# A change to a kernel

A Trainium2 kernel in raw Bass. Each change is traced through the code before it is run; then its result is given, and at the end why.

## The inputs

The reference program's inputs, by name, type and shape:

~~~text
L0_attn_x: float32 [1, 1024, 256]
L0_attn_Wq: float32 [16, 256, 16]
L0_attn_bq: float32 [16, 16]
L0_attn_Wk: float32 [16, 256, 16]
L0_attn_bk: float32 [16, 16]
L0_attn_Wv: float32 [16, 256, 16]
L0_attn_bv: float32 [16, 16]
L0_attn_Wo: float32 [256, 256]
L0_attn_bo: float32 [256]
L0_ffn_router_w: float32 [32, 256]
L0_ffn_router_b: float32 [32]
L0_ffn_gate_w: float32 [32, 192, 256]
L0_ffn_up_w: float32 [32, 192, 256]
L0_ffn_down_w: float32 [32, 256, 192]
L0_ffn_shared_gate_w: float32 [192, 256]
L0_ffn_shared_up_w: float32 [192, 256]
L0_ffn_shared_down_w: float32 [256, 192]
L1_attn_wq: float32 [256, 256]
L1_attn_wk: float32 [256, 256]
L1_attn_wv: float32 [256, 256]
L1_attn_wo: float32 [256, 256]
L1_ffn_w_norm: float32 [256]
L1_ffn_w_router: float32 [256, 32]
L1_ffn_w_gate: float32 [32, 256, 176]
L1_ffn_w_up: float32 [32, 256, 176]
L1_ffn_w_down: float32 [32, 176, 256]
L1_ffn_sw_gate: float32 [256, 704]
L1_ffn_sw_up: float32 [256, 704]
L1_ffn_sw_down: float32 [704, 256]
L1_ffn_w_shared_gate: float32 [256, 1]
~~~

## The kernel

This version passes the check below. Parts that the changes do not touch are left out, as marked.

~~~python
import numpy as np
import concourse.bass as bass
from concourse import mybir
from contextlib import ExitStack
F32 = mybir.dt.float32
BF16 = mybir.dt.bfloat16
I32 = mybir.dt.int32
U32 = mybir.dt.uint32
ALU = mybir.AluOpType
ACT = mybir.ActivationFunctionType
AX = mybir.AxisListType
P = 128
T = 1024
NT = T // P
D = 256
# ... lines 16 to 20 left out
CH = 512
NC = T // CH
TPC = CH // P
# ... lines 24 to 26 left out
LN_EPS = 1e-5
RMS_EPS = 1e-6
# ... lines 29 to 32 left out
Q_PARTS = (0, 0, 0, 1, 1, 1, 2)
K_PARTS = (0, 1, 2, 0, 1, 2, 0)
# ... lines 35 to 49 left out
SHARED_AT = (0, NC * (SFULL[0] + 1))
# ... lines 51 to 101 left out
CHUNK_UNITS = [sum(u[1] < TPC * (c + 1) for u in MAX_UNITS) for c in range(NC)]
# ... lines 103 to 136 left out
        if st >= HEAD_START:
            out.append(("weigh", st - HEAD_START))
        out += more
    return out
SCHEDULE = schedule()
REAR = (("turn", NPH - 1, 0), ("yT", 1, 0), ("yT", 1, 1), ("proj", 1, 0), ("proj", 1, 1), ("fT", 1, 0), ("fT", 1, 1),
        ("logits", 1, 0))
UNITS = [x for x in SCHEDULE if x[0] not in ("score", "weigh")] + list(REAR)
UNIT_NO = {x: n for n, x in enumerate(UNITS)}
def emptier(x):
    if x[0] == "rows":
        return "maxT"
    return "turn_act" if x in (("yT", 1, 0), ("fT", 1, 0)) else "unit_out"
EMPTIED = [(emptier(x), sum(emptier(z) == emptier(x) for z in UNITS[:n + 1])) for n, x in enumerate(UNITS)]
DIAGONAL = [b >= TPC * c for _, _, c, b in STEPS]
def masked_steps(st):
    return sum(DIAGONAL[:st + 1])
NORMS = (("attention0a", TPC), ("attention0b", TPC), ("experts0b", 2), ("attention1", TPC), ("experts1b", TPC), ("sum1", NT))
NORMED = {name: sum(t for _, t in NORMS[:n]) for n, (name, _) in enumerate(NORMS)}
DVE_NORMS = (("experts0a", TPC), ("experts0b", 2), ("attention1", TPC))
# ... lines 157 to 162 stand in the diff
def shared_bank(L, i):
    if L == 0:
        return i % 2 + 4
    return (i + 1) % 2 + 6 if i < TPC else i % 2
UP_ORDER = (tuple(range(NC * (SFULL[0] + 1))), (0, 1, 2, 3, 5, 4) + tuple(range(6, NC * (SFULL[1] + 1))))
UP_POS = tuple({u: q for q, u in enumerate(o)} for o in UP_ORDER)
def up_bank(L, u, x):
    q = UP_POS[L][u]
    return (4, 6, 7, 2)[q] + x * (1, 0, -4, 0)[q] if L == 0 else 4 + 2 * (q % 2) + x
def turned(tag):
    return KD * TURNS.index(tag)
class Chain:
    def __init__(self, eng, sem):
        self.eng, self.sem, self.n = eng, sem, 0
    def step(self, ins):
        self.n += 1
        ins.then_inc(self.sem, 1)
    def wait(self, back=0):
        self.eng.wait_ge(self.sem, self.n - back)
    def until(self, n):
# ... lines 183 to 186 left out
def build(nc, a, out):
    ctx = ExitStack()
    with ctx:
        sems = {}
        def S(name):
            if name not in sems:
                sems[name] = ctx.enter_context(nc.semaphore(name))
            return sems[name]
        def left(L, m, j, part):
            who, those = ("pool", POOL_PARTS) if (m, j) in POOL_PARTS else ("dve", DVE_PARTS)
            return S(f"left{part}_{who}"), len(those) * L + those.index((m, j)) + 1
# ... lines 198 to 207 left out
        def sb(name, shape, dt=F32):
            return ctx.enter_context(nc.sbuf_tensor(name, shape, dt))
# ... lines 210 to 218 left out
        before = sb("before", [P, P], BF16)
        ones = sb("ones", [P, P], BF16)
        stats = sb("stats", [P, NT, 6])
        mv = sb("mv", [P, NT, 2])
        rstd = sb("rstd", [P, NT])
        shift = sb("shift", [P, NT])
        owed = sb("owed", [P, NT])
        msq = sb("msq", [P, NT])
        rs_half = sb("rs_half", [P, NT])
        rs_sq = sb("rs_sq", [P, NT])
# ... lines 229 to 241 left out
        QA = sb("QA", [P, H, T], BF16)
        KA = sb("KA", [P, H, T], BF16)
# ... lines 244 to 274 left out
        def rowsT(L, i):
            return rowsT_all[:, :, i * P:(i + 1) * P] if L == 0 else rowsT_ring[:, i % RING, :, :]
        diags = (parts_k[:, :, :].rearrange("p r t -> p (r t)").bitcast(F32), X[:, 3072:3584])
        def gate_diag(x, k):
            n = (K * x + k) * P
            return diags[0][:, n:n + P] if x < PARTS else diags[1][:, k * P:(k + 1) * P]
        eact = X[:, 2048:3072].rearrange("p (r n) -> p r n", r=RING)
        esilu = X[:, 3072:4096].rearrange("p (r n) -> p r n", r=RING)
        ssilu = X[:, 3072:4096].rearrange("p (r n) -> p r n", r=2)
        shout = X[:, 4096:6144].rearrange("p (t n) -> p t n", t=NT)
        Vall = V[:, :, :, :].rearrange("p a b c -> p (a b c)")
        sums = [[t.rearrange("p (t n) -> p t n", t=NT) for t in (Vall[:, 2048:4096], X[:, 8192:10240], Vall[:, 0:2048], last)]
                for last in (hb[:, :, :].rearrange("p t n -> p (t n)"), X[:, 6144:8192])]
        onehot = X[:, 8192:9216].rearrange("p (t k e) -> p t k e", t=NT, k=K)
        prod = X[:, 9216:10240].rearrange("p (t k e) -> p t k e", t=NT, k=K)
        Vf = V[:, :, :, :].rearrange("p a b c -> p (a b c)")
        w_ex = KAf[:, 0:ROW_RING * EW].rearrange("p (r n) -> p r n", r=ROW_RING)
        w_rest = X[:, 6144:6144 + ROW_RING // 2 * D].rearrange("p (r n) -> p r n", r=ROW_RING // 2)
        rows = Vf[:, 0:ROW_RING * D].rearrange("p (r n) -> p r n", r=ROW_RING)
        at_place = Vf[:, 0:2048].bitcast(BF16).rearrange("p (t k n) -> p t k n", t=NT, k=K)
        token_parts = Vf[:, 2048:2048 + NT * K * NROWT].bitcast(BF16).rearrange("p (t k a n) -> p t k a n", t=NT, k=K, a=2)
# ... lines 296 to 301 stand in the diff
        spare_row = sb("spare_row", [P, TILES[0]])
        token_less = X[:, 7168:7168 + TILES[0]]
        filler = X[:, 7232:7232 + TILES[0]]
        token_rows_i = X[:, 7424:7424 + TILES[0]].bitcast(I32)
        iota_e = sb("iota_e", [P, E])
        iota_t = sb("iota_t", [P, TILES[0]])
        iota_p = sb("iota_p", [P, P], BF16)
        seg = X[:, 1024:1280].rearrange("p (a n) -> p a n", a=4)
        seg_of = X[0:E, 1280:1536].rearrange("p (a n) -> p a n", a=4)
        ones_f = X[:, 1536:1664]
        list_q = X[:, 1664:1664 + QR]
        row_at = X[:, 1792:1856]
        window_q = X[:, 1856:1920]
        in_seg = X[:, 1920:1984]
        upto_c = X[0:E, 1984:1984 + E]
        seg_row = X[:, 7616:7680]
        seg_at = X[0:1, 7680:7744].bitcast(I32)
        used = X[0:1, 7824:7888]
        used_f = X[0:1, 7888:7888 + OUT_RING]
        used_rows = X[0:1, 7892:7892 + OUT_RING].bitcast(I32)
        in_window = X[:, 7904:8160].rearrange("p (j n) -> p j n", j=QW)
# ... lines 323 to 356 left out
        def _(sp):
            xt = a["x"].rearrange("(t p) d -> p t d", p=P)
            for n in range(NC):
# ... lines 360 to 366 left out
            def row_of(dst, name, sem):
                n = dst.shape[1]
                sp.dma_start(dst[:, :], a[name].rearrange("(o n) -> o n", o=1).broadcast_to([P, n])).then_inc(sem, 16)
# ... lines 370 to 385 left out
            for L in range(2):
# ... lines 387 to 394 left out
                for m in range(KD):
                    for e in range(2):
                        g = 2 * m + e
                        for j, part in COPY_ORDER[m]:
                            dst, those = ((QA, Q_PARTS), (KA, K_PARTS))[j]
# ... lines 400 to 403 left out
                            for r in range(NPROD):
                                if those[r] == part:
                                    sp.dma_start(dst[r:KQ:NPROD, HG * g:HG * (g + 1), :],
# ... lines 407 to 470 left out
                for i in range(NTILE[L]):
                    if L == 0 and i == W_FIRST:
                        sp.wait_ge(S(f"rows_{W_FIRST - 1}"), 16)
                    if L == 1 and i == ROW_RING:
                        for n in range(NC):
# ... lines 476 to 482 left out
                    for x in range(OUT_RING):
                        sp.wait_ge(S(f"written_{x}"), those[x])
                for k, dst in enumerate(sums[L]):
                    if L == 1:
                        for x in range(OUT_RING):
                            g = E0[L] + NTILE[L] - K + k - x
                            sp.wait_ge(S(f"written_{g % OUT_RING}"), 16 * uses(g, OUT_RING))
                    for n in range(NC if k == K - 1 else 1):
                        w = NT // (NC if k == K - 1 else 1)
                        sp.dma_start(dst[:, n * w:(n + 1) * w, :],
                                     outs[L][k * T + n * w * P:k * T + (n + 1) * w * P, :].rearrange("(t p) d -> p t d", p=P))\
                          .then_inc(S(f"sum_in_{k}_{n}"), 16)
            for t0, t1 in OUT_TILES:
                sp.wait_ge(S("final"), t1)
                sp.dma_start(out.rearrange("(t p) d -> p t d", p=P)[:, t0:t1, :], xres[:, t0:t1, :]).then_inc(S("out"), 16)
            sp.wait_ge(S("out"), 16 * len(OUT_TILES))
        @block.gpsimd
        def _(pool):
            ch = Chain(pool, S("pool_own"))
            ch.step(pool.memset(empty[:, :], 0.0))
# ... lines 503 to 508 stand in the diff
            for t in (before, ones):
                ch.step(pool.memset(t[:, :], 1.0))
            ch.step(pool.memset(upto[:, :, :], 1.0))
            ch.step(pool.memset(minus, -float(E)))
            ch.step(pool.iota(iota_e[:, :], pattern=[[-1, E]], base=0, channel_multiplier=0,
                              allow_small_or_imprecise_dtypes=True))
            ch.step(pool.iota(iota_t[:, :], pattern=[[1, TILES[0]]], base=0, channel_multiplier=0,
                              allow_small_or_imprecise_dtypes=True))
            ch.step(pool.iota(iota_p[:, :], pattern=[[1, P]], base=0, channel_multiplier=0,
                              allow_small_or_imprecise_dtypes=True))
            ch.wait()
            pool.memset(empty[:, 0:1], 0.0).then_inc(S("empty"), 1)
            ch.step(pool.memset(row_limit[0:SPARE, :], 0.0))
            ch.step(pool.iota(spare_row[0:SPARE, :], pattern=[[SPARE, TILES[0]]], base=0, channel_multiplier=1,
                              allow_small_or_imprecise_dtypes=True))
            for t in (identf, identb):
                ch.step(pool.affine_select(out=t[:, :], in_=t[:, :], compare_op=ALU.not_equal, fill=1.0,
                                           base=0, pattern=[[-1, P]], channel_multiplier=1))
            ch.step(pool.affine_select(out=mask_q[:, :], in_=mask_q[:, :], compare_op=ALU.is_ge, fill=-BIG,
                                       base=0, pattern=[[-1, P]], channel_multiplier=1))
            ch.step(pool.affine_select(out=before[:, :], in_=before[:, :], compare_op=ALU.is_ge, fill=0.0,
                                       base=-1, pattern=[[1, P]], channel_multiplier=-1))
            for x in range(2):
                ch.step(pool.affine_select(out=upto[:, x, :], in_=upto[:, x, :], compare_op=ALU.is_ge, fill=0.0,
                                           base=x - 1, pattern=[[1, E]], channel_multiplier=-1))
            for j in range(QW):
                ch.link(pool.iota(q_no[QR * j:QR * (j + 1), :], pattern=[[0, 1]], base=j, channel_multiplier=QW,
                                  allow_small_or_imprecise_dtypes=True))
# ... lines 537 to 542 stand in the diff
                if L == 0:
                    ch.link(pool.memset(V[:, :, :, DH + 1:], 0.0))
                    pool.memset(V[:, :, :, DH:DH + 1], 1.0).then_inc(S("v_pad"), 1)
                else:
                    pool.wait_ge(*left(1, 0, 1, 2))
                    for j in range(2):
                        pool.wait_ge(S("qk_sb1"), (2 + j + 1) * NC)
                        ch.step(pool.tensor_tensor(by_rows(cos_late), qkf(1, j), by_rows(cos_t[:, :]), ALU.mult))
                        pool.wait_ge(S("swapped"), j + 1)
                        ch.link(pool.tensor_tensor(by_rows(swapped_late[:, j, :]), by_rows(swapped_late[:, j, :]),
                                                   by_rows(sin_t[:, :]), ALU.mult))
                        pool.tensor_tensor(qkf(1, j), by_rows(cos_late), by_rows(swapped_late[:, j, :]), ALU.add)\
                            .then_inc(S("roped"), 1)
                        pool.wait_ge(S("roped"), 2 + j + 1)
                for j in range(2):
                    take_part(pool, L, 1, j, 1)
                for st, (_, _, c, b) in enumerate(STEPS):
                    if L == 0 and st == PHASE_AT[4]:
                        pool.wait_ge(S("qa_rows0_3"), 16 * 2 * NPROD)
                        pool.memset(bias_parts, 0.0).then_inc(S("bias_parts"), 1)
                    if not DIAGONAL[st]:
                        continue
                    if st in (2, 3):
                        take_part(pool, L, 1, st - 2, 2)
                    off = b * P - c * CH
                    block_p = probs[:, st % PB, :, off:off + P]
                    pool.wait_ge(S(f"exp{L}"), 2 * st + 2)
# ... lines 570 to 575 stand in the diff
                    pool.wait_ge(S("zero_rest"), 1)
                pool.memset(acts[L][HALF:P, f * T:(f + 1) * T], 0.0).then_inc(S("zero_rest"), 1)
                pool.memset(w_sdn[HALF:P, f, :], 0.0).then_inc(S("zero_rest"), 1)
                for x in range(2):
                    no = HALF * (1 - x)
                    pool.memset(eact[no:no + HALF, x::2, P:2 * P], 0.0).then_inc(S("zero_rest"), 1)
                def rows_in(i):
                    g = NROWT * L + i
                    if i >= ROW_RING:
                        pool.wait_ge(S("e_tr"), g - ROW_RING + 1)
                    pool.indirect_dma_start(
                        out=rows[:, g % ROW_RING, :], out_offset=None, in_=token_rows[L],
                        in_offset=bass.IndirectOffsetOnAxis(ap=row_of_slot[L][:, i:i + 1], axis=0),
                        bounds_check=T - 1, oob_is_err=False).then_inc(S(f"rows_{g % ROW_RING}"), 16)
                def rows_to_outs(i):
                    g = E0[L] + i
                    pool.wait_ge(S("e_sb"), g + 1)
                    pool.indirect_dma_start(
                        out=outs[L], out_offset=bass.IndirectOffsetOnAxis(ap=token[L][:, i:i + 1], axis=0),
                        in_=erows[:, g % OUT_RING, :], in_offset=None,
                        bounds_check=K * T + SPARE * TILES[0] - 1, oob_is_err=False)\
                        .then_inc(S(f"written_{g % OUT_RING}"), 16)
                if L == 0:
                    pool.wait_ge(S("span"), 1)
                    ch.link(pool.tensor_copy(seg_n, count_i))
                    ch.link(pool.tensor_scalar(seg_n, seg_n, 1.0, has, ALU.add, ALU.mult))
                    pool.tensor_scalar(upto_n[:, :], upto[:, :, :].rearrange("p a e -> p (a e)"), seg_n, None, ALU.mult)\
                        .then_inc(S("upto"), 1)
                    ch.step(pool.tensor_scalar(span[:, 1:2], span[:, 1:2], 1.0, None, ALU.add))
                    ch.link(pool.tensor_copy(first_q, span_i[:, 0:1]))
                    pool.wait_ge(S("seg_range"), 1)
                    ch.link(pool.tensor_scalar(q_less, seg_range[:, 0:1], float(-QW), first_q, ALU.mult, ALU.add))
                    ch.step(pool.tensor_scalar(is_seg, iota_t[0:E, :], seg_range[:, 0:1], None, ALU.is_ge))
                    ch.link(pool.tensor_scalar(seg_of[:, 0, :], iota_t[0:E, :], seg_range[:, 1:2], None, ALU.is_lt))
                    ch.link(pool.tensor_tensor(is_seg, is_seg, seg_of[:, 0, :], ALU.mult))
                    for x, one in enumerate((span[:, 0:1], span[:, 1:2], q_less)):
                        ch.step(pool.tensor_scalar(seg_of[:, x, :], is_seg, one, None, ALU.mult))
                    ch.wait()
                    pool.tensor_scalar(seg_of[:, 3, :], is_seg, lane[0:E, 0:1], None, ALU.mult).then_inc(S("seg_of"), 1)
                pool.wait_ge(S("tokens"), L + 1)
                pool.wait_ge(S("rows_out"), 16 * NC * (L + 1))
                for i in range(ROWS_EARLY):
                    rows_in(i)
                if L == 1:
                    pool.wait_ge(S("outs_zero"), 16 * K)
                for i in range(NTILE[L]):
                    if i + ROWS_EARLY < NROWT:
                        rows_in(i + ROWS_EARLY)
# ... lines 624 to 629 stand in the diff
            def turn_out(tag, n):
                return S("xT_act" if n == 0 else "xT_dve"), turned(tag) + KD
            def transposes(src, ready):
                for n in range(NC):
                    pe.wait_ge(*ready[n])
                    for k in range(KD):
                        for i in range(TPC):
                            mm = pe.transpose(ps[:, KD * n + k, i * P:(i + 1) * P],
                                              src[:, TPC * n + i, k * P:(k + 1) * P], identf[:, :])
                        mm.then_inc(S("turned"), 1)
            for L in range(2):
                first = NORMED["attention0a" if L == 0 else "attention1"]
                transposes(xn, [(S("normed"), first + TPC), (S("normed"), first + NT) if L == 0
                                else (S("normed_dve"), DVE_NORMED["attention1"] + TPC)])
                pe.wait_ge(S("w_qkv"), 16 * (L + 1))
                def qk_product(u, k):
                    m, j, n = u // 4, u // 2 % 2, u % 2
                    if k == 0 and m == 0:
                        pe.wait_ge(*turn_out(f"a{L}", n))
                    elif k == 0:
                        pe.wait_ge(S(f"v_sb{L}"), 2 * (u - 4) + 2)
# ... lines 651 to 659 left out
                for i in range(NT):
                    pe.wait_ge(S(f"qk_sb{L}"), i // 2 + 1)
                    dst = ps[:, 4 + i // 2, i % 2 * D:(i % 2 + 1) * D]
                    for k in range(KD):
                        mm = pe.matmul(dst, xT[:, k, i * P:(i + 1) * P], w_qkv[:, 2, k, :],
# ... lines 665 to 673 left out
                def unit(x):
# ... lines 675 to 689 left out
                    elif x[0] == "rows":
                        _, g, c = x
                        pe.wait_ge(S(f"neg_max{L}"), PHASES.index((g, c)) + 1)
# ... lines 693 to 701 left out
                    elif x[0] == "yT":
                        _, c, k = x
                        pe.wait_ge(*out_of(("turn", PHASES.index((NG - 1, c)), 0)))
# ... lines 705 to 766 left out
                for x in SCHEDULE:
                    if x[0] == "max" and x[2] == 0:
                        pe.wait_ge(S(f"qa_rows{L}_{x[1]}"), 16 * 2 * NPROD)
                    if x == ("score", 0, 0):
                        pe.wait_ge(S(f"v_sb{L}"), NT)
                        pe.wait_ge(S("v_pad"), 1 + 2 * L)
                        pe.wait_ge(S(f"qk_sb{L}"), 2 * KD * NC)
# ... lines 774 to 820 left out
                pe.wait_ge(S(f"picked{L}"), NC)
# ... lines 822 to 874 left out
                else:
# ... lines 876 to 880 left out
                    for i in range(TPC):
                        if i < 2:
                            pe.wait_ge(S("s_act1"), nsc * NC - 2 + 2 * i)
# ... lines 884 to 933 left out
                pe.wait_ge(S(f"s_act{L}"), nsc * NC)
# ... lines 935 to 962 left out
                for k in range(K):
                    pe.wait_ge(S("gate_diag"), K * len(ON_PE[0]) * L + len(ON_PE[L]) * (k + 1))
                    for x, i in enumerate(ON_PE[L]):
                        if x == 0 or k == K - 1:
                            pe.wait_ge(S(f"sum_in_{k}_{i // TPC if k == K - 1 else 0}"), 16 * (L + 1))
                        mm = pe.matmul(ps[:, 2 + x, 0:D], gate_diag(x, k), sums[L][k][:, i, :],
# ... lines 969 to 972 left out
        def _(act):
            for L in range(2):
                def xT_copy():
                    for k in range(KD):
                        act.wait_ge(S("turned"), NC * turned(f"a{L}") + k + 1)
# ... lines 978 to 986 left out
                def norm(i, dst, src):
                    nc.scalar.activation(dst, src, ACT.Identity, bias=shift[:, i:i + 1], scale=rstd[:, i:i + 1])\
# ... lines 989 to 997 left out
                for n in range(NC if L == 0 else 1):
# ... lines 999 to 1004 left out
                def qk_out(u):
                    m, j, n = u // 4, u // 2 % 2, u % 2
                    act.wait_ge(S(f"qk_ps{L}"), u + 1)
                    dst = qkf(m, j)[:, 2 * n:2 * n + 2, :]
                    src = by_rows(ps[:, 4 + u % 4, :])
                    if L == 0:
                        ins = nc.scalar.activation(dst, src, ACT.Identity, bias=bias_qkv[:, j, m:m + 1])
                    else:
                        ins = nc.scalar.activation(dst, src, ACT.Copy)
                    ins.then_inc(S(f"qk_sb{L}"), 1)
                def split(m, j, part):
                    n = 2 * m + j
                    if part == 0 and L == 0:
                        act.wait_ge(S(f"qk_sb{L}"), (n + 1) * NC)
# ... lines 1019 to 1072 left out
                for x in SCHEDULE:
# ... lines 1074 to 1079 left out
                    elif x[0] == "rows":
# ... lines 1081 to 1086 left out
                        if PHASES.index((g, c)) < ROWS_BY_ACT:
                            act.wait_ge(S(f"maxT{L}"), PHASES.index((g, c)) + 1)
# ... lines 1089 to 1112 left out
                def token_hi():
                    if L == 0:
                        act.wait_ge(S("in_tile"), 1)
                    else:
                        act.wait_ge(S("picked1"), NC)
# ... lines 1118 to 1184 left out
                        nc.scalar.activation(gate_diag(x, k), identf[:, :], ACT.Copy,
                                             scale=xn[:, i, GATES_AT + k:GATES_AT + k + 1]).then_inc(S("gate_diag"), 1)
                if L == 1:
                    act.wait_ge(S("scaled"), SCALED["sum1"])
                    for i in range(NT):
                        norm(i, shout[:, i, :], shout[:, i, :])
        @block.vector
        def _(dve):
            ch = Chain(dve, S("dve_own"))
            v = nc.vector
            def inv_sqrt(dst, src, eps, t0, t1):
                y, half, sq, big = (t[:, t0:t1] for t in (dst, rs_half, rs_sq, rs_big))
                ch.step(v.tensor_scalar(sq, src, eps, None, ALU.add))
                ch.link(v.tensor_scalar(half, src, eps, -0.5, ALU.add, ALU.mult))
                ch.link(v.tensor_scalar(y.bitcast(I32), sq.bitcast(I32), -0.5, float(0x5F3759DF), ALU.mult, ALU.add))
                ch.step(v.tensor_tensor(sq, y, y, ALU.mult))
                ch.link(v.tensor_scalar(big, y, 1.5, None, ALU.mult))
                ch.link(v.tensor_tensor(sq, sq, half, ALU.mult))
                ch.link(v.scalar_tensor_tensor(sq, sq, 5.0 / 3.0, sq, ALU.add, ALU.mult))
                ch.link(v.scalar_tensor_tensor(y, sq, 1.25, big, ALU.add, ALU.mult))
# ... lines 1205 to 1216 stand in the diff
                if first:
                    ch.step(v.scalar_tensor_tensor(owed[:, t0:t1], mv[:, t0:t1, 0], -1.0, rstd[:, t0:t1], ALU.mult, ALU.mult))
                else:
                    ch.link(shift_of(t0, t1))
                    ch.step(v.tensor_tensor(owed[:, t0:t1], owed[:, t0:t1], shift[:, t0:t1], ALU.add))
            def add_scaled(tiles, src, stats_in):
                added = []
                for i in tiles:
                    ch.step(v.scalar_tensor_tensor(xres[:, i, :], src(i), rstd[:, i:i + 1], xres[:, i, :], ALU.mult, ALU.add))
                    added.append(ch.n)
                    if len(added) > 1:
                        ch.until(added[-2])
                        stats_in(i - 1)
                ch.until(added[-1])
                stats_in(tiles[-1])
            def norm_here(i, dst):
                return v.tensor_scalar(dst, xres[:, i, :], mv[:, i, 0:1], rstd[:, i:i + 1], ALU.subtract, ALU.mult)
            def xT_copy():
                for k in range(KD):
                    dve.wait_ge(S("turned"), NC * turned(f"a{L}") + KD + k + 1)
                    v.tensor_copy(xT[:, k, CH:T], ps[:, KD + k, :]).then_inc(S("xT_dve"), 1)
            halves = (list(range(0, TPC)), list(range(TPC, NT)))
            for L in range(2):
                for n in range(NC if L == 0 else 0):
# ... lines 1241 to 1247 stand in the diff
                    for i in range(TPC, NT):
                        norm_here(i, xn[:, i, 0:D]).then_inc(S("normed_dve"), 1)
                xT_copy()
                def turn_pairs(j, m):
                    swap = [x ^ HG for x in range(32)]
                    return v.stream_shuffle(by_rows((swapped_late if m else swapped)[:, j, :]), qkf(m, j), swap)
                if L == 1:
                    dve.wait_ge(S("rope"), 32)
                    for j in range(2):
                        q, by_sin = qkf(0, j), by_rows(swapped[:, j, :])
                        dve.wait_ge(S("qk_sb1"), (j + 1) * NC)
                        ch.link(turn_pairs(j, 0))
                        if j == 1:
                            take_part(dve, 1, 0, 0, 1)
                        ch.step(v.tensor_tensor(by_sin, by_sin, by_rows(sin_t[:, :]), ALU.mult))
                        ch.link(v.tensor_tensor(by_rows(by_cos[:, j, :]), q, by_rows(cos_t[:, :]), ALU.mult))
                        v.tensor_tensor(q, by_rows(by_cos[:, j, :]), by_sin, ALU.add).then_inc(S("roped"), 1)
                if L == 0:
                    take_part(dve, 0, 0, 0, 1)
                take_part(dve, L, 0, 0, 2)
                take_part(dve, L, 0, 1, 1)
                take_part(dve, L, 0, 1, 2)
                def turn_later(j):
                    dve.wait_ge(S("qk_sb1"), (2 + j + 1) * NC)
# ... lines 1272 to 1276 left out
                def take_unit(x):
                    n = UNIT_NO[x]
                    dve.wait_ge(S(f"unit{L}"), n + 1)
                    if x[0] == "max":
                        _, g, u = x
                        part, i, h0, nh, _, w = MAX_UNITS[u]
                        if g > 0 and u in (0, CHUNK_UNITS[0]):
                            dve.wait_ge(S(f"neg_max{L}"), PHASES.index((g - 1, part_chunk(u))) + 1)
# ... lines 1285 to 1287 left out
                        if u + 1 in CHUNK_UNITS:
                            c = CHUNK_UNITS.index(u + 1)
# ... lines 1290 to 1308 left out
                    elif x[0] in ("yT", "fT"):
                        _, c, k = x
                        dst = xT[:, k, CH * c:CH * (c + 1)]
                        if L == 0 and x[0] == "yT":
                            dve.wait_ge(S("bias_qkv"), 16)
                            ins = v.tensor_scalar(dst, ps[:, n % RB, :], bias_qkv[:, 2, k:k + 1], None, ALU.add)
                        else:
                            ins = v.tensor_copy(dst, ps[:, n % RB, :])
                        ins.then_inc(S(f"unit_out{L}"), 1)
                    elif x[0] == "proj":
                        _, c, j = x
                        for i in range(TPC * c + 2 * j, TPC * c + 2 * j + 2):
                            ch.step(v.bn_stats(stats[:, i, :], in_bank(i)))
                    else:
                        c = x[1]
                        t0, t1 = TPC * c, TPC * (c + 1)
                        lps = ps[:, n % RB, 0:TPC * NR[L]].rearrange("p (t e) -> p t e", t=TPC)
                        if L == 0:
                            v.tensor_tensor(lg[:, t0:t1, 0:E], lps,
                                            b_rt[:, :].rearrange("p (o e) -> p o e", o=1).broadcast_to([P, TPC, E]), ALU.add)\
                             .then_inc(S("unit_out0"), 1)
                        else:
# ... lines 1331 to 1337 stand in the diff
                            ins.then_inc(S(f"unit_out{L}"), 1)
                        else:
                            ch.step(ins)
# ... lines 1341 to 1350 stand in the diff
                def pick(c):
                    t0, t1 = TPC * c, TPC * (c + 1)
                    tiles = range(t0, t1)
                    dve.wait_ge(*out_of(("logits", c, 0)))
                    for i in tiles:
                        ch.step(v.max(top[:, i, :], lg[:, i, 0:E]))
                    ch.wait()
                    for i in tiles:
                        ch.step(v.max_index(tix[:, i, :], top[:, i, :], lg[:, i, 0:E]))
                    ch.wait()
                    ch.link(v.tensor_scalar(minus[:, t0:t1, 0:K], tix[:, t0:t1, 0:K], -1.0, None, ALU.mult))
                    if L == 1:
                        for i in tiles:
                            ch.step(v.max(minus_up[:, i, :], minus[:, i, :]))
                        ch.wait()
                    ch.link(v.tensor_tensor(
                        onehot[:, t0:t1],
                        iota_e[:, :].rearrange("p (a b e) -> p a b e", a=1, b=1).broadcast_to([P, TPC, K, E]),
                        (minus, minus_up)[L][:, t0:t1, 0:K].rearrange("p t (k o) -> p t k o", o=1).broadcast_to([P, TPC, K, E]),
                        ALU.is_equal))
                    with nc.allow_low_precision(reason="zeros and ones"):
                        v.tensor_reduce(picked[:, t0:t1, :], onehot[:, t0:t1].rearrange("p t k e -> p t e k"), AX.X,
                                        ALU.add).then_inc(S(f"picked{L}"), 1)
# ... lines 1374 to 1376 left out
                for x in UNITS[:-len(REAR)]:
# ... lines 1378 to 1390 left out
                    if x == ("proj", 0, 1):
                        add_output(0)
                        scales(0, TPC)
# ... lines 1394 to 1396 left out
                        else:
                            rms(0, TPC)
# ... lines 1399 to 1403 left out
                srest, erest = SHARED[L] - SFULL[L] * P, HALF
                nsc = SFULL[L] + 1
                actv = acts[L][:, 0:nsc * T].rearrange("p (c t) -> p c t", c=nsc)
                def shared_mult(u):
                    n, j = divmod(u, nsc)
                    q = UP_POS[L][u]
                    dve.wait_ge(S("s_silu"), SHARED_AT[L] + q + 1)
                    if j < SFULL[L]:
                        ins = v.tensor_tensor(actv[:, j, n * CH:(n + 1) * CH], ps[:, up_bank(L, u, 1), :],
                                              ssilu[:, q % 2, :], ALU.mult)
                    else:
                        up = slice(HALF, HALF + srest)
                        ins = v.tensor_tensor(actv[0:srest, j, n * CH:(n + 1) * CH], ps[up, up_bank(L, u, 0), :],
                                              ssilu[up, q % 2, :], ALU.mult)
                    ins.then_inc(S(f"s_act{L}"), 1)
                take_unit(("turn", NPH - 1, 0))
                take_unit(("yT", 1, 1))
                pick(0)
                take_unit(("proj", 1, 0))
                take_unit(("proj", 1, 1))
# ... lines 1424 to 1430 stand in the diff
                        norm_here(i, xn[:, i, 0:D]).then_inc(S("normed_dve"), 1)
                    shared_mult(0)
                    take_unit(("fT", 1, 1))
# ... lines 1434 to 1440 stand in the diff
                    shared_mult(2)
                    take_unit(("fT", 1, 1))
                    shared_mult(3)
                    shared_mult(5)
                take_unit(("logits", 1, 0))
                pick(1)
                def top_less():
                    if L == 1:
                        ch.link(v.tensor_tensor(prod[:, :, :, :], onehot[:, :, :, :],
                                                lg[:, :, 0:E].rearrange("p t (o e) -> p t o e", o=1)
                                                .broadcast_to([P, NT, K, E]), ALU.mult))
                        ch.link(v.tensor_reduce(gate[:, :, :], prod[:, :, :, :], AX.X, ALU.add))
                    ins = v.tensor_tensor(gate[:, :, :], top[:, :, 0:K] if L == 0 else gate[:, :, :], top[:, :, 0:1].broadcast_to([P, NT, K]), ALU.subtract)
                    ins.then_inc(S(f"less_top{L}"), 1)
                    if L == 1:
                        v.tensor_tensor(gall[:, :, :], lg[:, :, 0:E], top[:, :, 0:1].broadcast_to([P, NT, E]), ALU.subtract)\
                         .then_inc(S("less_top1"), 1)
                def gates():
                    dve.wait_ge(S(f"gate_exp{L}"), 1 + L)
                    ch.link(v.tensor_reduce(gsum[:, :], gate[:, :, :] if L == 0 else gall[:, :, :], AX.X, ALU.add))
# ... lines 1461 to 1472 left out
                else:
                    shared_mult(4)
                    dve.wait_ge(S("sgate"), 1)
                    ch.step(v.tensor_scalar(sgate[:, :], sgate[:, :], 1.0, 0.5, ALU.add, ALU.mult))
                dve.wait_ge(S(f"ranks{L}"), 1)
                rank = ps[:, RANKS, 0:NT * E].rearrange("p (t e) -> p t e", t=NT)
                if L == 0:
# ... lines 1480 to 1482 left out
                    ch.link(v.scalar_tensor_tensor(span[:, 1:2], span[:, 0:1], -1.0, cnt[:, :], ALU.add, ALU.add))
# ... lines 1484 to 1487 left out
                    ins = v.tensor_tensor(dest[:, :, :], rank,
                                          tbeg[:, :].rearrange("p (o e) -> p o e", o=1).broadcast_to([P, NT, E]), ALU.add)
                else:
                    ch.step(v.tensor_scalar(dest[:, :, :], rank, CAP - 0.5, SKIP, ALU.is_gt, ALU.mult))
                    ch.link(v.tensor_scalar(tbeg[:, :], iota_e[:, :], -float(CAP), None, ALU.mult))
                    ch.link(v.tensor_tensor(dest[:, :, :], dest[:, :, :], rank, ALU.add))
                    ins = v.tensor_tensor(dest[:, :, :], dest[:, :, :],
                                          tbeg[:, :].rearrange("p (o e) -> p o e", o=1).broadcast_to([P, NT, E]), ALU.add)
# ... lines 1496 to 1500 left out
                ch.link(v.tensor_reduce(slot[:, :, :], prod[:, :, :, :], AX.X, ALU.add))
# ... lines 1502 to 1511 left out
                def tokens():
# ... lines 1513 to 1516 left out
                    v.tensor_tensor(less, ps[:, LISTS, 2 * P:2 * P + n], fill, ALU.add).then_inc(S("less"), 1)
                    dve.wait_ge(S("less"), L + 1)
                    if L == 0:
                        ch.link(v.tensor_scalar(token_row, less, float(K * T), None, ALU.add))
                        v.tensor_scalar(row_of_slot[0][:, :], token_row, T - 1, None, ALU.bitwise_and).then_inc(S("tokens"), 1)
                    else:
                        ch.link(v.scalar_tensor_tensor(fill, less, 0.0, spare_row[:, 0:n], ALU.is_equal, ALU.mult))
                        v.scalar_tensor_tensor(token[L][:, 0:n], less, float(K * T), fill, ALU.add, ALU.add)\
# ... lines 1525 to 1528 left out
                        v.tensor_tensor(row_of_slot[L][:, :], token_row, fill, ALU.add).then_inc(S("tokens"), 1)
                def segments():
# ... lines 1531 to 1533 left out
                    ch.link(v.scalar_tensor_tensor(row_at, iota_t[:, :], float(QW), seg[:, 2, :], ALU.mult, ALU.add))
                    ch.link(v.tensor_scalar(window_q, row_at, float((NROWT - 1) * QW), None, ALU.min))
                    v.tensor_scalar(seg_at, window_q[0:1, :], float(QR), None, ALU.mult).then_inc(S("segments"), 1)
                def used_segments():
                    ch.link(v.tensor_scalar(used, seg[0:1, 1, :], 0.0, 16.0, ALU.is_gt, ALU.mult))
                    ch.link(v.tensor_reduce(used_f, used.rearrange("o (m x) -> o x m", x=OUT_RING), AX.X, ALU.add))
                    v.tensor_copy(used_rows, used_f).then_inc(S("segments"), 1)
                def places():
# ... lines 1542 to 1548 left out
                    ch.link(v.tensor_scalar(seg_row, window_q, float(QR), lane[:, 0:1], ALU.mult, ALU.add))
# ... lines 1550 to 1556 left out
                    v.scalar_tensor_tensor(token[0][:, :], seg_row, float(K * T), filler, ALU.add, ALU.add)\
# ... lines 1558 to 1578 left out
                else:
                    ch.link(v.scalar_tensor_tensor(place, minus_up[:, :, 0:K], float(CAP), slot[:, :, :],
                                                   ALU.mult, ALU.add))
# ... lines 1582 to 1590 left out
                    def gated(tiles):
                        for i in tiles:
                            dve.wait_ge(S("sh_down"), NT + i + 1)
                            v.scalar_tensor_tensor(shout[:, i, :], ps[:, shared_bank(L, i), 0:D], sgate[:, i:i + 1], hb[:, i, :],
                                                   ALU.mult, ALU.add).then_inc(S("sh_sb"), 1)
# ... lines 1596 to 1624 left out
                def add_plane(k, tiles):
                    dve.wait_ge(S(f"sum_in_{k}_{tiles[0] // TPC if k == K - 1 else 0}"), 16 * (L + 1))
                    for i in tiles:
                        if i in added:
                            ch.until(added[i])
                        ins = v.scalar_tensor_tensor(shout[:, i, :], sums[L][k][:, i, :],
                                                     xn[:, i, GATES_AT + k:GATES_AT + k + 1], shout[:, i, :],
                                                     ALU.mult, ALU.add)
# ... lines 1633 to 1638 left out
                def summed(i):
                    return ps[:, 2 + ON_PE[0].index(i), 0:D] if L == 0 and i in ON_PE[0] else shout[:, i, :]
                if L == 0:
                    dve.wait_ge(S("sh_sb"), NT)
                    for k in range(K - 1):
                        add_plane(k, on_dve)
                    dve.wait_ge(S("summed0"), 1)
                else:
                    gated(halves[1][:2])
                    add_plane(0, halves[0])
                    gated(halves[1][2:3])
                    add_plane(1, halves[0])
                    gated(halves[1][3:])
                    dve.wait_ge(S("sh_sb"), NT + NT)
                    add_plane(0, halves[1][:-2])
                    add_plane(1, halves[1][:-2])
                    add_plane(2, on_dve)
                for tiles in halves:
                    add_plane(K - 1, [i for i in tiles if i in on_dve])
                    for i in tiles:
                        if i in on_dve:
                            ch.until(added[i])
                        else:
                            x = ON_PE[L].index(i)
                            dve.wait_ge(S("planes_ps"), len(ON_PE[0]) * L + x + 1)
# ... lines 1664 to 1670 stand in the diff
                    owe(False, 0, NT)
# ... lines 1672 to 1678 stand in the diff
                    for i in range(NT):
                        dve.wait_ge(S("normed"), NORMED["sum1"] + i + 1)
                        v.tensor_tensor(xres[:, i, :], xres[:, i, :], shout[:, i, :], ALU.add).then_inc(S("final"), 1)
def kernel(**inputs):
    import concourse.bacc as bacc
    from concourse.bass_utils import run_bass_kernel_spmd
    g = {k: np.asarray(v) for k, v in inputs.items()}
    d = {}
    d["x"] = g["L0_attn_x"].reshape(T, D)
    def by_four(w):
        s = w.shape[:-1]
        return np.swapaxes(w.reshape(s + (NG, HG, DH)), -1, -2).reshape(s + (D,))
    d["qkv0"] = np.stack([f(g[f"L0_attn_{n}"].transpose(1, 0, 2).reshape(D, D))
                          for n, f in (("Wq", by_four), ("Wk", by_four), ("Wv", np.asarray))])
    d["qkv1"] = np.stack([f(g[f"L1_attn_{n}"].T) for n, f in (("wq", by_four), ("wk", by_four), ("wv", np.asarray))])
    d["wo0"] = g["L0_attn_Wo"]
    d["wo1"] = g["L1_attn_wo"].T
    d["bqkv"] = np.stack([f(g[f"L0_attn_{n}"].reshape(D)).reshape(KD, P)
                          for n, f in (("bq", by_four), ("bk", by_four), ("bv", np.asarray))]).transpose(2, 0, 1)
    d["bo"] = g["L0_attn_bo"]
# ... lines 1699 to 1705 left out
        both = np.concatenate([gate[..., :n], upw[..., :n], np.pad(gate[..., n:], fill), np.pad(upw[..., n:], fill)],
                              axis=-1)
# ... lines 1708 to 1735 left out
~~~

## The check

Each version is built for the chip and then run in the instruction-level simulator with its race detector on. The run must end, and the outputs must be finite and agree with the reference within bounds. A version can fail by a data race, a semaphore race, a deadlock, NaN or inf, wrong values, a read of memory that it has not written, or a refusal by the build. The simulator fills memory that was never written with NaN and refuses most reads of bytes that still belong to an earlier tile. The race detector takes semaphore waits and drains, with what follows from them, as order. Queue order serves between TensorE's matmuls and transposes, except in the row-tile case below; on another engine it does not order a compute instruction's write after an earlier compute instruction's read, whatever the distance. It also counts as data races, when nothing orders them, two engines on one PSUM bank and 32-partition quadrant, reads included; two matmuls from different row tiles of one tiling mode into one bank and quadrant; and two Pool instructions in which different Q7 cores both read or both write the same 16 partitions, the cores being counted from each operand's start partition. A wait on an engine's compute instruction covers its earlier compute instructions. Most reads of SBUF or PSUM bytes last written under another tensor's name are refused, padding included.

## Change 1, to the kernel above

~~~diff
--- before.py
+++ after.py
@@ -157,6 +157,7 @@
 DVE_NORMED = {name: sum(t for _, t in DVE_NORMS[:n]) for n, (name, _) in enumerate(DVE_NORMS)}
 SCALES = ("attention0a", "attention0b", "experts0b", "attention1", "experts1b", "sum1")
 SCALED = {name: n + 1 for n, name in enumerate(SCALES)}
+ROOTS = ("front0", "front1", "tail0", "tail0_again", "sums0", "sums0_again", "tail1", "tail1_again", "tail1_rms", "sums1")
 DVE_PARTS = ((0, 0), (0, 1))
 POOL_PARTS = ((1, 0), (1, 1))
 TURNS = ("a0", "a1")
@@ -296,6 +297,7 @@
         in_tile = X[:, 9216:9728].bitcast(BF16).rearrange("p (t k n) -> p t k n", t=NT, k=K)
         empty = sb("empty", [P, D])
         lane = sb("lane", [P, 1])
+        minus_half = sb("minus_half", [P, NT])
         token = [sb(f"token{L}", [P, TILES[L]], I32) for L in range(2)]
         row_of_slot = [sb(f"row_of_slot{L}", [P, NROWT], I32) for L in range(2)]
         row_limit = sb("row_limit", [P, 1])
@@ -503,6 +505,7 @@
             ch.step(pool.iota(lane[:, :], pattern=[[0, 1]], base=0, channel_multiplier=1,
                               allow_small_or_imprecise_dtypes=True))
             ch.step(pool.memset(row_limit[:, :], float(T)))
+            ch.step(pool.memset(minus_half[:, :], -0.5))
             ch.step(pool.memset(spare_row[:, :], float(2 * T)))
             for t in (identf, identb, mask_q):
                 ch.step(pool.memset(t[:, :], 0.0))
@@ -537,6 +540,12 @@
             ch.wait()
             pool.memset(empty[:, 0:1], 0.0).then_inc(S("consts"), 1)
             pool.wait_ge(S("consts"), 1)
+            def root(name, dst, t0, t1):
+                pool.wait_ge(S("root_in"), ROOTS.index(name) + 1)
+                pool.tensor_tensor(dst[:, t0:t1], rs_sq[:, t0:t1], minus_half[:, t0:t1], ALU.pow).then_inc(S("root_out"), 1)
+                pool.wait_ge(S("root_out"), ROOTS.index(name) + 1)
+            for n in range(NC):
+                root(f"front{n}", rstd, TPC * n, TPC * (n + 1))
             for L in range(2):
                 if L == 1:
                     pool.wait_ge(S("e_down"), NTILE[0])
@@ -570,6 +579,10 @@
                     pool.affine_select(out=block_p, in_=block_p, compare_op=ALU.is_ge, fill=0.0, base=0,
                                        pattern=[[0, HG], [1, P]], channel_multiplier=-1).then_inc(S(f"masked{L}"), 1)
                 pool.wait_ge(S(f"unit{L}"), UNIT_NO["proj", 1, 1] + 1)
+                root(f"tail{L}", rstd, TPC, NT)
+                root(f"tail{L}_again", rstd, TPC, NT)
+                if L == 1:
+                    root("tail1_rms", msq, TPC, NT)
                 f = SFULL[L]
                 if L == 0:
                     pool.memset(ones_f, 1.0).then_inc(S("zero_rest"), 1)
@@ -624,6 +637,9 @@
                     if i == 0:
                         pool.wait_ge(S("places"), L + 1)
                     rows_to_outs(i)
+                root(f"sums{L}", rstd, 0, NT)
+                if L == 0:
+                    root("sums0_again", rstd, 0, NT)
         @block.tensor
         def _(pe):
             pe.wait_ge(S("consts"), 1)
@@ -1205,12 +1221,18 @@
                 ch.link(v.tensor_tensor(sq, y, y, ALU.mult))
                 ch.link(v.tensor_tensor(sq, sq, half, ALU.mult))
                 ch.link(v.scalar_tensor_tensor(y, sq, 1.5, y, ALU.add, ALU.mult))
-            def scales(t0, t1):
+            def root_here(name, src, eps, t0, t1):
+                v.tensor_scalar(rs_sq[:, t0:t1], src, eps, None, ALU.add).then_inc(S("root_in"), 1)
+                dve.wait_ge(S("root_out"), ROOTS.index(name) + 1)
+            def scales(t0, t1, name=None):
                 ch.wait()
                 for i in range(t0, t1):
                     ch.step(v.bn_aggr(mv[:, i, :], stats[:, i, :]))
                 ch.wait()
-                inv_sqrt(rstd, mv[:, t0:t1, 1], LN_EPS, t0, t1)
+                if name is None:
+                    inv_sqrt(rstd, mv[:, t0:t1, 1], LN_EPS, t0, t1)
+                else:
+                    root_here(name, mv[:, t0:t1, 1], LN_EPS, t0, t1)
             def shift_of(t0, t1):
                 return v.scalar_tensor_tensor(shift[:, t0:t1], mv[:, t0:t1, 0], -1.0, rstd[:, t0:t1], ALU.mult, ALU.mult)
             def owe(first, t0, t1):
@@ -1241,7 +1263,7 @@
                     dve.wait_ge(S(f"x_in{n}"), 16)
                     for i in halves[n]:
                         ch.step(v.bn_stats(stats[:, i, :], xres[:, i, :]))
-                    scales(TPC * n, TPC * (n + 1))
+                    scales(TPC * n, TPC * (n + 1), f"front{n}")
                     shift_of(TPC * n, TPC * (n + 1)).then_inc(S("scaled"), 1)
                 if L == 1:
                     shift_of(0, TPC).then_inc(S("scaled"), 1)
@@ -1331,7 +1353,7 @@
                             v.tensor_copy(lg[:, t0:t1, :], lps).then_inc(S("unit_out1"), 1)
                 def add_output(c):
                     t0, t1 = TPC * c, TPC * (c + 1)
-                    scales(t0, t1)
+                    scales(t0, t1, f"tail{L}" if c == 1 else None)
                     def stats_in(i):
                         ins = v.bn_stats(stats[:, i, :], xres[:, i, :])
                         if i % 2 == 1:
@@ -1341,10 +1363,13 @@
                     add_scaled(range(t0, t1), in_bank, stats_in)
                     owe(L == 0, t0, t1)
                     dve.wait_ge(S(f"unit_out{L}"), EMPTIED[UNIT_NO["proj", c, 1]][1])
-                def rms(t0, t1):
+                def rms(t0, t1, name=None):
                     ch.link(v.tensor_tensor(msq[:, t0:t1], rstd[:, t0:t1], rstd[:, t0:t1], ALU.mult))
                     ch.link(v.tensor_tensor(msq[:, t0:t1], msq[:, t0:t1], mv[:, t0:t1, 1], ALU.mult))
-                    inv_sqrt(msq, msq[:, t0:t1], RMS_EPS, t0, t1)
+                    if name is None:
+                        inv_sqrt(msq, msq[:, t0:t1], RMS_EPS, t0, t1)
+                    else:
+                        root_here(name, msq[:, t0:t1], RMS_EPS, t0, t1)
                 def by_norm(i):
                     v.scalar_tensor_tensor(xn[:, i, 0:D], hb[:, i, :], msq[:, i:i + 1], w_nm[:, :], ALU.mult, ALU.mult)\
                      .then_inc(S("xn_f1"), 1)
@@ -1424,7 +1449,7 @@
                 add_output(1)
                 if L == 1:
                     shared_mult(0)
-                scales(TPC, NT)
+                scales(TPC, NT, f"tail{L}_again")
                 shift_of(TPC, NT).then_inc(S("scaled"), 1)
                 if L == 0:
                     for i in range(TPC + 2, NT):
@@ -1434,7 +1459,7 @@
                     shared_mult(1)
                 else:
                     shared_mult(1)
-                    rms(TPC, NT)
+                    rms(TPC, NT, "tail1_rms")
                     for i in range(TPC, NT):
                         dve.wait_ge(S("normed"), NORMED["experts1b"] + i - TPC + 1)
                         by_norm(i)
@@ -1664,7 +1689,7 @@
                             if L == 1:
                                 ch.link(v.tensor_tensor(shout[:, i, :], shout[:, i, :], ps[:, 2 + x, 0:D], ALU.add))
                         ch.step(v.bn_stats(stats[:, i, :], summed(i)))
-                scales(0, NT)
+                scales(0, NT, f"sums{L}")
                 if L == 0:
                     add_scaled(range(NT), summed,
                                lambda i: ch.step(v.bn_stats(stats[:, i, :], xres[:, i, :])))
@@ -1672,7 +1697,7 @@
                     for x in range(OUT_RING):
                         g = NTILE[0] - 1 - x
                         dve.wait_ge(S(f"written_{g % OUT_RING}"), 16 * uses(g, OUT_RING))
-                    scales(0, NT)
+                    scales(0, NT, "sums0_again")
                 else:
                     ch.link(shift_of(0, NT))
                     v.tensor_tensor(shift[:, :], shift[:, :], owed[:, :], ALU.add).then_inc(S("scaled"), 1)
~~~

### Trace

**Step 1. The diff, hunk by hunk.**
- `ROOTS`: a tuple of ten names that numbers the new handshakes.
- `minus_half`: new SBUF tensor [P, NT] fp32, 32 bytes per partition.
- Pool start: `memset(minus_half, -0.5)` in the `pool_own` chain.
- Pool `root(...)`: waits on `root_in`, computes `rs_sq ** minus_half` into `rstd` or `msq`, increments `root_out`. Two calls follow at once, front0 and front1.
- Pool after `unit{L}` for `("proj",1,1)`: tail roots on columns 4:8, two in layer 0 and three in layer 1.
- Pool after the `rows_to_outs` loop: `sums{L}` on 0:8, and `sums0_again` in layer 0.
- Vector: `root_here`, and optional names on `scales` and `rms`.
- Vector call sites: front, `add_output`, tail again, `tail1_rms`, sums, sums again.

**Step 2. Do the two engines meet the names in one order?**
Pool in layer 0: front0 (waits `root_in` >= 1), front1 (2), tail0 (3), tail0_again (4), sums0 (5), sums0_again (6). Layer 1: tail1 (7), tail1_again (8), tail1_rms (9), sums1 (10).
Vector in layer 0: the front loop runs `for n in range(NC if L == 0 else 0)`, NC = 2, giving 1 and 2. `add_output(0)` gives None, since only `c == 1` is named. `add_output(1)` is tail0 = 3, `scales(TPC, NT, ...)` is 4, then 5 and 6. Layer 1: `add_output(1)` is 7, the tail again 8, `rms(TPC, NT, "tail1_rms")` 9, `scales(0, NT, ...)` 10.
`sums0_again` is in the layer-0 branch on both sides. The sequences agree at every position, as do the column ranges: front 0:4 and 4:8, tails 4:8, sums 0:8. Only the rms root goes to `msq`, on both sides.

**Step 3. Can a semaphore wait be met by another increment?**
`root_in` is incremented by Vector only. The increment to n+2 is issued after Vector's wait for `root_out` >= n+1, so the value cannot run ahead. `root_out` is incremented by Pool only, and each increment follows a wait on the matching `root_in`. Neither is cleared. The count is exact at each wait.

**Step 4. Is `minus_half` written before its read?**
Its memset is a `ch.step`, followed by a `ch.wait()` ahead of the `empty` memset, and again by the `ch.wait()` ahead of `consts`. Pool then waits on `consts` itself. The GPSIMD engine page in the Trainium skill warns that consecutive Pool instructions are no barrier between cores; here the wait exists anyway, and every operand covers partitions 0 to 127.

**Step 5. `rs_sq` between the engines.**
Write: `v.tensor_scalar(rs_sq[:, t0:t1], src, eps, None, ALU.add).then_inc(S("root_in"), 1)`. Pool reads after waiting on that increment. Vector's next write of `rs_sq` comes after its `root_out` wait, which is on the reading instruction itself. This holds also when the next user is `inv_sqrt`, whose first instruction writes `sq`.
The reverse case: front1 then `inv_sqrt` on 0:4 in `add_output(0)`, then tail0 on 4:8. The last `rs_sq` read in `inv_sqrt` is the `ch.link` on `y`. Later `ch.wait()` calls in `scales` cover it before root_here.
For the first tail trip, columns 4:8 of `rs_sq` hold front1's value and are fully rewritten.

**Step 6. `mv` read and its later rewrite.**
`root_here` reads `mv` without stepping the chain, so could the next `bn_aggr` overwrite it unordered? Vector waits on `root_out`, Pool reached that only through `root_in`, the completion of the read. Closed by transitivity. The `bn_aggr` writes before it are closed by `ch.wait()`.

**Step 7. Pool's write of `rstd` against older readers.**
Readers of `rstd` are Vector (`add_scaled`, `shift_of`, `owe`, `norm_here`, `rms`, `inv_sqrt`) and Scalar (`norm`, `scale=rstd[:, i:i+1]`). Pool's wait on `root_in` covers every earlier Vector instruction. For tail0_again these include `owe(L == 0, ...)` and `add_scaled`, whose last step is waited by `ch.until(added[-1])`.
Scalar's reads can be ordered through waits Vector has taken. `inv_sqrt` wrote the same columns at the same call sites, so its destination writes needed those waits too; the Vector waits before each `root_here` carry into Pool's write. The exact Scalar waits are partly in omitted lines. None of the Vector waits before the call sites is removed.

**Step 8. Readers after Pool's write.**
Vector: each `root_here` ends with the `root_out` wait, before `shift_of`, `owe`, `add_scaled` or `norm_here`. Scalar waits on `scaled`, incremented by a Vector `shift_of` issued after that wait, so the Pool write is ordered before it. For `msq`, `by_norm` is a Vector instruction after the wait.
In `tail1_rms` the source is `msq[:, t0:t1]` and the destination the same columns; Pool writes only after the Vector read completed. The two preceding `ch.link` products are waited.

**Step 9. Does Pool's blocking hold back something Vector needs first?**
Front: Pool waits on Vector, which waits on `x_in`; `consts` has already been signalled, so neither sp nor PE needs Pool there. `v_pad` comes later and is needed only at the score stage.
Tail 0: Pool has passed all `masked0` work and `unit0` for `("proj",1,1)`. Vector reaches `add_output(1)` after `take_unit(("proj",1,1))`, with `pick(0)` before it, which prints no Pool wait. Between roots 3 and 4 no shared multiply runs.
Tail 1: between 7 and 8 stands `shared_mult(0)`, and `shared_mult(1)` before 9. Both wait on `s_silu`. Could the silu need Pool's `zero_rest`, now held behind root 9? The memsets cover `acts[L][HALF:P, f...]`, `w_sdn[HALF:P, f, :]` and `eact` halves, operands of the down products and experts; in layer 1 u = 0 and 1 are up products of chunk 0 using `ssilu` and banks 4 to 7. The PE and Scalar lines are omitted, so this rests on operands only.
Sums 0: Pool has issued every `rows_to_outs`; Vector needs `sum_in`, fed by sp after `written`. Before root 6 Vector waits for `written_*`, DMAs already issued. Pool's layer-1 prologue waits on `qk_sb1`, produced after the layer-1 norms, so nothing before root 6 can depend on it.
Sums 1: the same shape, and Pool has nothing after it.

**Step 10. Do the delayed memsets expose a race?**
Delaying Pool adds order and removes none. `shared_mult` in the partial tile writes `actv[0:srest, ...]`, while Pool writes partitions from HALF, which are disjoint if `srest` <= HALF. Every `zero_rest` increment is kept.

**Step 11. Legality and values.**
The Pool operands are all fp32 SBUF, with identical [128, 4] or [128, 8] shapes. Pool touches no PSUM. The Trainium skill does not say whether `pow` is allowed in a Pool `tensor_tensor`; `ALU.pow` as the operator is the untested point. The value is (var + eps)^-0.5 with positive base, so no NaN, and at least as exact as the replaced iteration. Growth is 32 bytes and two semaphores; neither total can be formed.

**Step 12. Weighing.**
No printed line gives a race, cycle or stale read. The riskiest new access is Pool's write of `rstd` under other engines' readers. It is closed before by `pool.wait_ge(S("root_in"), ROOTS.index(name) + 1)` and after by `dve.wait_ge(S("root_out"), ROOTS.index(name) + 1)`. Remaining doubts are a refusal of `pow` on Pool and a hidden dependence on `zero_rest` in layer 1. The forecast is a pass.

Verdict before the run: it passes the check (chance of passing: 84 in 100).

### Result

The version passed the check. It also gave the right result on a Trainium2 chip.

## Why change 1 passed

A near version failed with a data race:

~~~text
RaceCondition: Serialization hazard (Pool instruction with Q7 core 4 writing SBUF partitions 64-79 then Pool instruction with Q7 core 0 writing SBUF partitions 64-79): the earlier instruction is Pool instruction #237 and engine Pool is only synchronized with Pool instructions through #236 when the current instruction issues; two Q7 cores both reading, or both writing, the same 16 SBUF partitions at the same time can corrupt data and hang the Pool engine (seen on trn2 hardware). Make the Pool engine wait for the earlier instruction's completion before it issues the current one.
Earlier instruction:
[cut]
~~~

From that version to this one:

~~~diff
--- before.py
+++ after.py
@@ -544,4 +544,5 @@
                 pool.wait_ge(S("root_in"), ROOTS.index(name) + 1)
                 pool.tensor_tensor(dst[:, t0:t1], rs_sq[:, t0:t1], minus_half[:, t0:t1], ALU.pow).then_inc(S("root_out"), 1)
+                pool.wait_ge(S("root_out"), ROOTS.index(name) + 1)
             for n in range(NC):
                 root(f"front{n}", rstd, TPC * n, TPC * (n + 1))
~~~

The change most easily breaks where a root is followed on Pool by an instruction whose operand starts at another partition. `root` operates on all 128 partitions from start 0, so Q7 core 4 writes partitions 64-79. In layer 1 the root `"tail1_rms"` is followed directly by `pool.memset(acts[L][HALF:P, f * T:(f + 1) * T], 0.0)`. If `HALF` is 64 (its definition is not printed), core 0 writes partitions 64-79 there. In layer 0 `pool.wait_ge(S("zero_rest"), 1)` stands between them: it waits on the `ones_f` memset and so also covers the roots before it. Layer 1 has no such wait.

The line that keeps it right is the last of `root`: `pool.wait_ge(S("root_out"), ROOTS.index(name) + 1)`, 9 for `"tail1_rms"`. The near version lacks only this line. Its message reports core 4 then core 0 writing partitions 64-79, with Pool synchronized only through #236 and not #237. The text is cut, so the layer-1 pair is likely, not named. Vector's wait on `root_out` orders Vector, not Pool's next issue.

The rule comes from the message and the check's statement: two cores writing the same 16 partitions need a Pool wait or an explicit drain between them. The GPSIMD page adds that consecutive Pool instructions are no barrier between cores.

The trace in hindsight. The forecast was right, but the deciding line was missed. Step 4 cites the cross-core warning only for `minus_half`. Step 1 omits `root`'s closing wait. Step 10 tests the memsets after the roots by bytes and semaphores, never by core, and step 12 closes the risk with `root_in` and Vector's wait, neither of which orders the layer-1 memset that follows the last tail root on Pool.

Step 8 is false in "incremented by a Vector `shift_of`" as a general statement: for `"sums1"` the increment of `scaled` is on `v.tensor_tensor(shift[:, :], shift[:, :], owed[:, :], ALU.add)`. It still follows the `root_out` wait.

Steps 7 and 9 rest partly on left-out Scalar and PE lines. The result settles that the build accepts `ALU.pow` on Pool and that the later `zero_rest` causes no deadlock; the separate chip run gave the right result.

To carry over. When a change puts a Pool instruction before existing Pool writes, compare the operands' start partitions. If different Q7 cores would write the same 16 partitions, look for a Pool wait that covers the earlier instruction, or an explicit drain, between them, in each layer's branch.
